# A change to a kernel

A Trainium2 kernel in raw Bass. Each change is traced through the code before it is run; then its result is given, and at the end why.

## The kernel

This version passes the check below. Parts that the changes do not touch are left out, as marked.

~~~python
import concourse.bass as bass
from concourse import mybir
from contextlib import ExitStack
FP32 = mybir.dt.float32
BF16 = mybir.dt.bfloat16
I32 = mybir.dt.int32
ALU = mybir.AluOpType
ACT = mybir.ActivationFunctionType
AXX = mybir.AxisListType.X
P = 128
D = 128
J = 8
# ... lines 13 to 15 left out
GROUP = 2 * P
# ... lines 17 to 19 left out
SUMS = HEADS * HS
STATE = SUMS + HEADS
EPS = 1e-5
# ... lines 23 to 28 stand in the diff
        return
    eng.wait_ge(sem, value)
class Chain:
    def __init__(self, eng, sem):
        self.eng, self.sem, self.base, self.k = eng, sem, 0, 0
# ... lines 34 to 44 left out
    def leave(self, count):
        assert self.k == self.per, f"this loop's body marks {self.k}"
        self.base, self.k = self.fixed + count * self.per, 0
def loop(eng, turns, body, chain=None, per=0):
    body(0)
    with eng.Fori(1, turns - 1) as i:
        if chain:
            chain.enter(i, 1, per)
        body(i)
    if chain:
        chain.leave(turns - 2)
    body(turns - 1)
def slot_turn(i, k, slots=LOADS):
    return STEP // slots * i + k // slots
def loop_chunks(eng, chunks, body, chain=None, per=0):
    def step(i):
# ... lines 61 to 70 stand in the diff
    return None if isinstance(i, int) and i == 0 else (i - 1, STEP - 1)
def gnn_kernel(nc, x, src, dst, edge_attr, We, be, W1, b1, g1, beta1, W2, b2, g2, beta2, eps,
               WL1, WL2, bL2, WL3, out):
    N = x.shape[0]
    E = src.shape[0]
    DE = edge_attr.shape[1]
    CHUNKS = -(-N // CHUNK)
# ... lines 78 to 81 left out
    EDGE_COLS = -(-E // (4 * P)) * 4
    FULL_P = E // EDGE_COLS
    REM = E - FULL_P * EDGE_COLS
    GROUPS = EDGE_COLS // 2
# ... lines 86 to 92 stand in the diff
    def dram(name, cols):
        return nc.dram_tensor(name, (NPAD, cols), FP32, kind="Internal").ap()
    h_t, agg1, agg2 = dram("h", D), dram("agg1", D), dram("agg2", D)
# ... lines 96 to 98 left out
    def chunked(table, rows=P):
        return table.rearrange("(m p j) f -> m p (j f)", p=P, j=J)
    def at(view, m, rows=P):
        if isinstance(m, int):
            return view[m, 0:rows, :]
        return view[bass.ds(m, 1), 0:rows, :].rearrange("a p f -> (a p) f")
    def node_rows(table, m, rows=P):
        if isinstance(m, int):
            v = table[m * CHUNK:m * CHUNK + rows * J, :]
# ... lines 108 to 112 left out
    with ctx:
        ident = sb("ident", [P, P])
# ... lines 115 to 120 left out
        WLT = [sb(f"WLT{n}", [P, D]) for n in range(3)]
# ... lines 122 to 125 left out
        index = sb("index", [P, GROUPS, 4, 2], I32)
        lo_digit = sb("lo_digit", [P, EDGE_COLS])
        hi_digit = sb("hi_digit", [P, EDGE_COLS])
# ... lines 129 to 145 left out
class Turns:
# ... lines 147 to 150 left out
    def wait(self, sem, t):
        self.eng.wait_ge(sem, t + 1 if isinstance(t, int) else self.count)
        self.eng.reg_add(self.count, self.count, 1)
# ... lines 154 to 163 left out
    def sb(self, name, shape, dt=FP32):
        return self.ctx.enter_context(self.nc.sbuf_tensor(f"{self.tag}_{name}", shape, dt))
    def ps(self, name, shape, dt=FP32):
        return self.ctx.enter_context(self.nc.psum_tensor(f"{self.tag}_{name}", shape, dt))
    def sem(self, name):
        self.sems.append(self.nc.alloc_semaphore(f"{self.tag}_{name}"))
        return self.sems[-1]
    def block(self):
        return self.ctx.enter_context(self.nc.Block())
def prepare(nc, g):
    N, E, DE = g["N"], g["E"], g["DE"]
    EC, GROUPS, FULL_P, REM, CHUNKS = g["EDGE_COLS"], g["GROUPS"], g["FULL_P"], g["REM"], g["CHUNKS"]
    keys, index, ident = g["keys"], g["index"], g["ident"]
    with Scope(nc, "prep") as sc:
# ... lines 178 to 187 left out
        later = sc.sb("later", [P, 2 * EC])
# ... lines 189 to 191 left out
        keyb = [sc.sb(f"keyb{s}", [P, 2, P]) for s in range(2)]
# ... lines 193 to 201 left out
        dve_step, wt_ready, keyb_ready, rows_ready, marked = (
            sc.sem(n) for n in ("dve_step", "wt_ready", "keyb_ready", "rows_ready", "marked"))
# ... lines 204 to 234 left out
        def _(act):
            h_v = g["chunked"](g["h_t"])
            act.wait_ge(scale_ready, 1)
            def scale(i, k):
                m, s, l = STEP * i + k, k % 2, k % LOADS
                act.wait_ge(x_in[l], 16 * (slot_turn(i, k) + 1))
                wait(act, stored[s], 16 * slot_turn(i, k, 2))
# ... lines 242 to 265 left out
        def _(pe):
# ... lines 267 to 276 left out
            def rows(i):
                for s in range(2):
# ... lines 279 to 284 left out
                    last.then_inc(rows_ready, 1)
            loop(pe, GROUPS, rows)
        @block.vector
        def _(dve):
            ch = Chain(dve, dve_step)
            dve.wait_ge(params_in, 16 * (NPARAM - 1))
            nc.vector.tensor_scalar(g["gin_scale"][:, :], g["gin_scale"][:, :], 1.0, None, ALU.add).then_inc(scale_ready, 1)
# ... lines 292 to 318 left out
            ch.mark(nc.vector.tensor_copy(g["lo_digit"][:, :], digit[:, 0, :]))
            ch.mark(nc.vector.tensor_tensor(g["hi_digit"][:, :], digit[:, 1, :], digit[:, 2, :], ALU.add))
            def spread(q, s):
                wait(dve, marked, q - 1)
                nc.vector.tensor_scalar(keyb[s][:, :, :],
                                        keys[:, bass.ds(2 * q, 2)].unsqueeze(2).to_broadcast([P, 2, P]), 1.0, None,
                                        ALU.mult).then_inc(keyb_ready, 1)
            def count(i):
                for s in range(2):
# ... lines 328 to 330 left out
                    dve.wait_ge(rows_ready, q + 1)
                    for c in range(2):
                        last = nc.vector.scalar_tensor_tensor(
                            out=mark[s][:, c, :], in0=key_rows[s], scalar=keyb[s][:, c, 0:1],
                            in1=later_mask[:, c, :], op0=ALU.is_equal, op1=ALU.mult,
                            accum_out=later[:, bass.ds(2 * q + c, 1)])
                    last.then_inc(marked, 1)
            spread(0, 0)
            loop(dve, GROUPS, count)
            dve.wait_ge(marked, 2 * GROUPS)
            spare_flat = spare[:, :, :].rearrange("p q c -> p (q c)")
            ch.mark(nc.vector.tensor_scalar(later[:, :], later[:, :], 1.0, None, ALU.min))
            ch.mark(nc.vector.tensor_tensor(own[:, :], spare_flat, keys[:, :], ALU.subtract))
            ch.sync()
            ch.mark(nc.vector.tensor_tensor(own[:, :], own[:, :], later[:, :], ALU.mult))
            ch.sync()
            ch.mark(nc.vector.tensor_tensor(own[:, :], own[:, :], keys[:, :], ALU.add))
            ch.sync()
            own_v = own[:, :].rearrange("p (n q c) -> p n q c", n=2, c=2)
            raw_v = raw[:, :, :].rearrange("p n (q c) -> p n q c", c=2)
            nc.vector.tensor_copy(index[:, :, 0, :], own_v[:, 1, :, :])
# ... lines 352 to 359 stand in the diff
            m = 2 * i + s
            wait(sp, pace, m - 1)
            for table, value in tables:
                sp.dma_start(g["at"](g["chunked"](table), m), value).then_inc(cleared, 16)
    loop(sp, pairs, clear)
    sp.wait_ge(cleared, 16 * len(tables) * 2 * pairs)
def slot_step(i, s, ahead):
    return i + (s + ahead) // 2, (s + ahead) % 2
def degrees_and_first_sum(nc, g):
    DE, EC, GROUPS, EPAIRS = g["DE"], g["EDGE_COLS"], g["GROUPS"], g["EPAIRS"]
    FULL_P, REM, E, NCOLS = g["FULL_P"], g["REM"], g["E"], g["NCOLS"]
    keys, index, ident, x, h_t = g["keys"], g["index"], g["ident"], g["x"], g["h_t"]
    with Scope(nc, "l0") as sc:
        two = range(2)
# ... lines 374 to 384 stand in the diff
        msg = [sc.sb(f"msg{s}", [P, 2, D]) for s in two]
        hot_lo = [sc.sb(f"hot_lo{s}", [P, 2, P], BF16) for s in two]
        hot_hi = [sc.sb(f"hot_hi{s}", [P, 2, NCOLS], BF16) for s in two]
        p_keys = sc.ps("p_keys", [P, 512])
        p_attr = sc.ps("p_attr", [P, 512])
# ... lines 390 to 396 stand in the diff
            sc.sem(n) for n in ("gi_ready", "oi_ready", "keyb_ready", "rows_ready", "eq_ready"))
        attr_now_ready, attrT_psum, attrT_ready, msg_psum, attrT_used, msg_ready = (
            sc.sem(n) for n in ("attr_now_ready", "attrT_psum", "attrT_ready", "msg_psum", "attrT_used", "msg_ready"))
        summed, sums_ready, hot_ready, hot_used, ones_ready, deg_ready, sq_ready = (
# ... lines 401 to 408 stand in the diff
            ea = g["edge_attr"]
            sp.dma_start(attr[0:FULL_P, :, :],
                         ea[0:FULL_P * EC, :].rearrange("(p k) f -> p k f", k=EC)).then_inc(attr_in, 16)
            sp.dma_start(attr[FULL_P:FULL_P + 1, 0:REM, :], ea[FULL_P * EC:E, :][None, :, :]).then_inc(attr_in, 16)
            clear_tables(sp, g, [(g["agg1"], zero[:, :])], cleared, summed, g["PAIRS"])
        @block.gpsimd
        def _(pool):
            nc.gpsimd.memset(zero[:, :], 0.0).then_inc(zero_ready, 1)
            pool.wait_ge(zero_ready, 1)
            nc.gpsimd.memset(attr[96:P, :, :], 0.0).then_inc(attr_zero, 1)
            pool.wait_ge(attr_zero, 1)
# ... lines 420 to 451 stand in the diff
                    last = nc.tensor.matmul(p_keys[:, c * P:(c + 1) * P], keyb[s][:, c, :], ident[:, :],
                                            start=True, stop=True)
                last.then_inc(rows_ready, 1)
                pe.wait_ge(attr_now_ready, t + 1)
                wait(pe, attrT_ready, t)
                for c in two:
# ... lines 458 to 533 stand in the diff
        def _(dve):
            for s in two:
                nc.vector.memset(attr_now[s][:, 2 * DE:DE + P], 0.0)
# ... lines 537 to 574 stand in the diff
            if HI2:
                last = nc.vector.tensor_scalar(g["deg1"][:, 512:NCOLS], p_deg[:, 1, 0:HI2], 1.0, None, ALU.add)
# ... lines 577 to 580 left out
def first_norm(nc, g):
    N, CHUNKS = g["N"], g["CHUNKS"]
    moments, W1T = g["moments"], g["W1T"]
    with Scope(nc, "bn1") as sc:
        two, slots = range(2), range(LOADS)
# ... lines 586 to 604 left out
        def _(sp):
            def load(i, k):
# ... lines 607 to 609 left out
                sp.dma_start(flat(hb[s]), g["at"](aggv, m)).then_inc(h_in[s], 16)
            loop_chunks(sp, CHUNKS, load)
        @block.vector
        def _(dve):
            def add(i, k):
                m, s = STEP * i + k, k % LOADS
                dve.wait_ge(h_in[s], 16 * (slot_turn(i, k) + 1))
# ... lines 617 to 644 left out
        def _(pe):
            def products(i, k):
                m, s = STEP * i + k, k % LOADS
                r = g["rows_of"](m)
                pe.wait_ge(h_in[s], 16 * (slot_turn(i, k) + 1))
                first, final = isinstance(i, int) and m == 0, isinstance(i, int) and m == CHUNKS - 1
# ... lines 651 to 658 left out
            nc.tensor.transpose(p_row[0:1, 0:P], moments[:, D:D + 1], g["ident"][:, :]).then_inc(pe_step, 1)
# ... lines 660 to 675 left out
def mlp(nc, g):
    CHUNKS, LAST = g["CHUNKS"], g["LAST"]
    W1T, W2T, ident = g["W1T"], g["W2T"], g["ident"]
    with Scope(nc, "mlp") as sc:
        two = range(2)
# ... lines 681 to 725 left out
        def _(dve):
            def evacuate(i, k, q):
                u = 2 * (STEP * i + k) + q
                dve.wait_ge(h_used, u + 1)
                wait(dve, z1_ready, u - 1)
                nc.vector.tensor_copy(hT[q][:, :], p_hT[q][:, :]).then_inc(hT_ready, 1)
# ... lines 732 to 742 left out
            def step(i, k):
                for q in two:
                    if next_half(i, k, q):
                        evacuate(*next_half(i, k, q))
                    if half_before(i, k, q):
                        count(*half_before(i, k, q))
# ... lines 749 to 775 left out
            def evacuate(i, k, q):
                u = 2 * (STEP * i + k) + q
                s = k % 2
                act.wait_ge(z2_psum, u + 1)
                if q == 0:
                    wait(act, stored[s], 16 * slot_turn(i, k, 2))
                    wait(act, z2_counted, u - 2)
                nc.scalar.copy(z2[s][:, q * HALF:(q + 1) * HALF], p_z2[q][:, :]).then_inc(z2_ready, 1)
            def step(i, k):
                for q in two:
                    relu(i, k, q)
                    if half_before(i, k, q):
                        evacuate(*half_before(i, k, q))
# ... lines 789 to 819 left out
            def step(i, k):
                for q in two:
                    first(i, k, q)
                    if next_half(i, k, q):
                        turn(*next_half(i, k, q))
                    if half_before(i, k, q):
                        second(*half_before(i, k, q))
# ... lines 827 to 829 left out
class NodeNorm:
# ... lines 831 to 841 left out
        self.step = sc.sem("dve_step")
# ... lines 843 to 845 left out
    def round(self, dve, ch, cur, prev, add_u=None, scale2=None, scale=None):
        nc, st = self.nc, self.stats
        rows = iter(range(J - ACT_ROWS))
# ... lines 849 to 883 left out
        if prev:
            wait(dve, self.stored[ps], 16 * slot_turn(*prev, 2))
# ... lines 886 to 923 left out
    def apply_act(self, act, i, k):
        m, s = STEP * i + k, k % 2
        act.wait_ge(self.scale_ready, m + 1)
        wait(act, self.stored[s], 16 * slot_turn(i, k, 2))
# ... lines 928 to 931 left out
    def store(self, act, i, k, where):
# ... lines 933 to 935 left out
        rows = where.shape[0]
        act.dma_start(where, self.y[s][0:rows, :, :].rearrange("p j f -> p (j f)")).then_inc(self.stored[s], 16)
    def finish(self, act, chunks):
        for s in range(2):
            act.wait_ge(self.stored[s], 8 * chunks)
def flat(b):
    return b[:, :, :].rearrange("p j f -> p (j f)")
def ahead(pairs, i, s):
    return None if isinstance(i, int) and i == pairs - 1 and s == 1 else slot_step(i, s, 1)
def per_node(table, i, k):
    return table[:, bass.ds((STEP * i + k) * J, J)]
def first_layer_out(nc, g):
    CHUNKS, LAST = g["CHUNKS"], g["LAST"]
    with Scope(nc, "out1") as sc:
        two = range(2)
# ... lines 951 to 971 left out
        def _(act):
            def relu(i, k):
                m, s, l = STEP * i + k, k % 2, k % LOADS
                act.wait_ge(z_in[l], 16 * (slot_turn(i, k) + 1))
# ... lines 976 to 978 left out
            def step(i, k):
                b = chunk_before(i, k)
                if next_chunk(CHUNKS, i, k):
                    relu(*next_chunk(CHUNKS, i, k))
                if b:
                    nn.apply_act(act, *b)
                nn.root(act, i, k)
                if b:
                    nn.store(act, *b, g["at"](outv, STEP * b[0] + b[1]))
# ... lines 988 to 994 left out
            def step(i, k):
                m, s = STEP * i + k, k % 2
                pe.wait_ge(r_ready, m + 1)
                wait(pe, nn.u_ready, m - 1)
                for j in range(J):
                    last = nc.tensor.transpose(p_r[s][:, j * D:(j + 1) * D], rb[s][:, j * P:(j + 1) * P],
                                               g["ident"][:, :])
                last.then_inc(turned, 1)
            loop_chunks(pe, CHUNKS, step)
        @block.vector
        def _(dve):
            ch = Chain(dve, nn.step)
            def add(i, k):
                m, s, l = STEP * i + k, k % 2, k % LOADS
                dve.wait_ge(x_in[l], 16 * (slot_turn(i, k) + 1))
                dve.wait_ge(turned, m + 1)
                nn.free_u(dve, m)
                nc.vector.tensor_tensor(flat(nn.u[s]), p_r[s][:, :], xb[l][:, :], ALU.add).then_inc(nn.u_ready, 1)
            def step(i, k):
                prev = chunk_before(i, k)
                nn.round(dve, ch, (i, k), prev, add_u=lambda: add(i, k),
                         scale=per_node(g["norm"], *prev) if prev else None)
            loop_chunks(dve, CHUNKS, step, ch, 8)
            nn.round(dve, ch, None, LAST, scale=per_node(g["norm"], *LAST))
def aggregate(nc, g, tag, table, acc, key_at, gather_kind, owner_kind, clear_state=False):
    EC, GROUPS, EPAIRS = g["EDGE_COLS"], g["GROUPS"], g["EPAIRS"]
# ... lines 1021 to 1035 stand in the diff
        if clear_state:
            fresh = sc.sb("fresh", [P, J, STATE])
            fresh_ready, cleared = sc.sem("fresh_ready"), sc.sem("cleared")
        block = sc.block()
        if clear_state:
            @block.sync
            def _(sp):
                sp.wait_ge(fresh_ready, 1)
                clear_tables(sp, g, [(g["state_t"], flat(fresh))], cleared, summed, g["PAIRS"])
        @block.gpsimd
        def _(pool):
            if clear_state:
# ... lines 1048 to 1139 stand in the diff
    with Scope(nc, "conv_" + tag) as sc:
        two = range(2)
        xb = [sc.sb(f"xb{l}", [P, J, D]) for l in range(LOADS)]
        ab = [sc.sb(f"ab{l}", [P, J, D]) for l in range(LOADS)]
        gb = [sc.sb(f"gb{s}", [P, J, D]) for s in two] if first else None
# ... lines 1145 to 1156 left out
        def _(sp):
            def load(i, k):
                m, l = STEP * i + k, k % LOADS
                wait(sp, v_ready, m - LOADS + 1)
                sp.dma_start(flat(xb[l]), g["at"](xv, m)).then_inc(x_in[l], 16)
                if not first:
                    wait(sp, turned, m - LOADS + 1)
                sp.dma_start(flat(ab[l]), g["at"](av, m)).then_inc(a_in[l], 16)
            loop_chunks(sp, CHUNKS, load)
        @block.gpsimd
        def _(pool):
            def step(i, k):
                m, s, l = STEP * i + k, k % 2, k % LOADS
                pool.wait_ge(x_in[l], 16 * (slot_turn(i, k) + 1))
                if first:
                    pool.wait_ge(a_in[l], 16 * (slot_turn(i, k) + 1))
# ... lines 1173 to 1187 left out
        def _(pe):
            def turn(i, k):
# ... lines 1190 to 1192 left out
                else:
                    pe.wait_ge(a_in[l], 16 * (slot_turn(i, k) + 1))
                wait(pe, gT_ready, m - 1)
                rows = gb[s] if first else ab[l]
                for j in range(J):
                    last = nc.tensor.transpose(p_g[s][:, j * P:(j + 1) * P], rows[:, j, :], g["ident"][:, :])
# ... lines 1199 to 1212 left out
        def _(act):
            def evacuate(i, k):
                m, s = STEP * i + k, k % 2
                act.wait_ge(turned, m + 1)
                wait(act, o_ready, m - 1)
                nc.scalar.copy(gT[s][:, :], p_g[s][:, :]).then_inc(gT_ready, 1)
            def step(i, k):
                b = chunk_before(i, k)
                if next_chunk(CHUNKS, i, k):
                    evacuate(*next_chunk(CHUNKS, i, k))
                if b:
                    nn.apply_act(act, *b)
                nn.root(act, i, k)
                if b:
                    nn.store(act, *b, g["at"](outv, STEP * b[0] + b[1]))
# ... lines 1228 to 1233 left out
        def _(dve):
            ch = Chain(dve, nn.step)
            def add(i, k):
# ... lines 1237 to 1240 left out
                nc.vector.tensor_tensor(flat(nn.u[s]), p_o[s][:, :], flat(vb[s]), ALU.add).then_inc(nn.u_ready, 1)
            def step(i, k):
                prev = chunk_before(i, k)
                nn.round(dve, ch, (i, k), prev, add_u=lambda: add(i, k),
                         scale2=per_node(g["norm2"], i, k) if first else None,
                         scale=per_node(g["norm"], *prev) if first and prev else None)
            loop_chunks(dve, CHUNKS, step, ch, 9 if first else 7)
            nn.round(dve, ch, None, LAST, scale=per_node(g["norm"], *LAST) if first else None)
def attention(nc, g):
    GROUPS, EPAIRS = g["GROUPS"], g["EPAIRS"]
    keys, index, ident, x3_t, state_t, WT = (g[n] for n in ("keys", "index", "ident", "x3_t", "state_t", "WLT"))
    WT = WT[2]
    SCALE = HD ** -0.5
    with Scope(nc, "attn") as sc:
        two = range(2)
        gi = [sc.sb(f"gi{s}", [P, 4], I32) for s in two]
        oi = [sc.sb(f"oi{s}", [P, 4], I32) for s in two]
        keyb = [sc.sb(f"keyb{s}", [P, 2, P]) for s in two]
        eq = [sc.sb(f"eq{s}", [P, 2, GROUP]) for s in two]
# ... lines 1260 to 1274 left out
        p_keys = sc.ps("p_keys", [P, 512])
# ... lines 1276 to 1278 left out
        p_sums = [sc.ps(f"p_sums{s}", [P, 512]) for s in two]
        arrived = [sc.sem(f"arrived{s}") for s in two]
# ... lines 1281 to 1292 left out
        def _(pool):
            gathers, scatters = Turns(pool, sc.tag + "_gathers"), Turns(pool, sc.tag + "_scatters")
            states = Turns(pool, sc.tag + "_states")
            def gather(i, s):
                t = 2 * i + s
                wait(pool, S["turned"], t - 1)
                gathers.wait(S["gi_ready"], t)
                for c in range(4):
                    pool.indirect_dma_start(ends[s][:, c, :], None, x3_t,
                                            bass.IndirectOffsetOnAxis(ap=gi[s][:, c:c + 1], axis=0)
                                            ).then_inc(arrived[s], 16)
# ... lines 1304 to 1365 left out
            def step(i):
                for s in two:
                    back(i, s)
                    if ahead(EPAIRS, i, s):
                        middle(*ahead(EPAIRS, i, s))
                    if second_next(i, s):
                        front(*second_next(i, s))
# ... lines 1373 to 1378 left out
            def front(i, s):
                t = 2 * i + s
                act.wait_ge(S["turned"], t + 1)
                wait(act, S["ft_psum"], t - 1)
                nc.scalar.copy(endsT[s][:, :], p_endsT[:, :]).then_inc(S["endsT_ready"], 1)
                act.wait_ge(S["ft_psum"], t + 1)
                wait(act, S["terms_ready"], t - 1)
                nc.scalar.copy(flat(ft[s]), p_ft[:, :]).then_inc(S["ft_ready"], 1)
# ... lines 1387 to 1414 left out
            def spread(i, s):
                t = 2 * i + s
                wait(dve, S["eq_ready"], t - 1)
                nc.vector.tensor_copy(keyb[s][:, :, :],
                                      keys[:, bass.ds(2 * t, 2)].unsqueeze(2).to_broadcast([P, 2, P])
                                      ).then_inc(S["keyb_ready"], 1)
# ... lines 1421 to 1504 left out
    CHUNKS, LAST = g["CHUNKS"], g["LAST"]
    with Scope(nc, "out4") as sc:
        two = range(2)
# ... lines 1508 to 1529 left out
            def step(i, k):
                m, s, l = STEP * i + k, k % 2, k % LOADS
                pool.wait_ge(inv_ready, m + 1)
                wait(pool, nn.u_ready, m - 1)
                nc.gpsimd.tensor_tensor(
                    mean_ft[s][:, :, :].rearrange("p j (h f) -> p j h f", h=HEADS),
                    sb_[l][:, :, 0:SUMS].rearrange("p j (h f) -> p j h f", h=HEADS)[:, :, :, 0:HD],
                    inv[s][:, :, :].unsqueeze(3).to_broadcast([P, J, HEADS, HD]), ALU.mult
                    ).then_inc(mean_ready, 1)
# ... lines 1539 to 1541 left out
            def step(i, k):
                b = chunk_before(i, k)
                if b:
                    nn.apply_act(act, *b)
                nn.root(act, i, k)
                if b:
                    nn.store(act, *b, g["node_rows"](g["out"], STEP * b[0] + b[1], P))
# ... lines 1549 to 1572 left out
            def step(i, k):
                if next_chunk(CHUNKS, i, k):
                    invert(*next_chunk(CHUNKS, i, k))
                nn.round(dve, ch, (i, k), chunk_before(i, k), add_u=lambda: add(i, k))
# ... lines 1577 to 1599 left out
~~~

## The check

Each version is built for the chip and then run in the instruction-level simulator with its race detector on. The run must end, and the outputs must be finite and agree with the reference within bounds. A version can fail by a data race, a semaphore race, a deadlock, NaN or inf, wrong values, a read of memory that it has not written, or a refusal by the build. The simulator fills memory that was never written with NaN and refuses most reads of bytes that still belong to an earlier tile.

## Change 1, to the kernel above

~~~diff
--- before.py
+++ after.py
@@ -23,6 +23,7 @@
 LOWEST = -3.0e38
 STEP = 14
 LOADS = 7
+LEAD = 4
 ACT_ROWS = 5
 def wait(eng, sem, value):
     if isinstance(value, int) and value <= 0:
@@ -61,10 +62,12 @@
         for k in range(STEP):
             body(i, k)
     loop(eng, chunks // STEP, step, chain, per * STEP)
+def later(chunks, i, k, n):
+    if k + n < STEP:
+        return i, k + n
+    return None if isinstance(i, int) and i == chunks // STEP - 1 else (i + 1, k + n - STEP)
 def next_chunk(chunks, i, k):
-    if k + 1 < STEP:
-        return i, k + 1
-    return None if isinstance(i, int) and i == chunks // STEP - 1 else (i + 1, 0)
+    return later(chunks, i, k, 1)
 def chunk_before(i, k):
     if k:
         return i, k - 1
@@ -86,7 +89,7 @@
     EPAIRS = GROUPS // 2
     NCOLS = CHUNKS * J
     assert CHUNKS % 2 == 0 and (N - (CHUNKS - 1) * CHUNK) % J == 0 and N + GROUP < NPAD
-    assert CHUNKS % STEP == 0 and CHUNKS // STEP > 2 and EPAIRS > 2 and GROUPS >= CHUNKS
+    assert CHUNKS % STEP == 0 and CHUNKS // STEP > 2 and GROUPS % STEP == 0 and EPAIRS > 2 and GROUPS >= CHUNKS
     ctx = ExitStack()
     def sb(name, shape, dt=FP32):
         return ctx.enter_context(nc.sbuf_tensor(name, shape, dt))
@@ -352,8 +355,6 @@
             nc.vector.tensor_copy(index[:, :, 1, :], raw_v[:, 0, :, :])
             nc.vector.tensor_copy(index[:, :, 2, :], raw_v[:, 1, :, :])
             nc.vector.tensor_copy(index[:, :, 3, :], own_v[:, 0, :, :])
-def gathered(i, s, lag=0):
-    return 32 * (i + 1 - lag)
 def clear_tables(sp, g, tables, cleared, pace, pairs):
     def clear(i):
         for s in range(2):
@@ -374,11 +375,11 @@
         zero = sc.sb("zero", [P, W])
         attr = sc.sb("attr", [P, EC, DE])
         columns = sc.sb("columns", [P, max(NCOLS, P)])
-        gi = [sc.sb(f"gi{s}", [P, 2], I32) for s in two]
+        gi = [sc.sb(f"gi{r}", [P, 2], I32) for r in range(LOADS)]
         oi = [sc.sb(f"oi{s}", [P, 2], I32) for s in two]
         keyb = [sc.sb(f"keyb{s}", [P, 2, P]) for s in two]
         eq = [sc.sb(f"eq{s}", [P, 2, GROUP]) for s in two]
-        rows = [sc.sb(f"rows{s}", [P, 2, D]) for s in two]
+        rows = [sc.sb(f"rows{r}", [P, 2, D]) for r in range(LOADS)]
         sums = [sc.sb(f"sums{s}", [P, 2, D]) for s in two]
         attr_now = [sc.sb(f"attr_now{s}", [P, 2 * DE + P - DE]) for s in two]
         attrT = [sc.sb(f"attrT{s}", [DE + 1, 2, P]) for s in two]
@@ -390,7 +391,7 @@
         p_sums = [sc.ps(f"p_sums{s}", [P, 512]) for s in two]
         p_msg = [sc.ps(f"p_msg{s}", [P, 512]) for s in two]
         p_deg = sc.ps("p_deg", [P, 2, 512])
-        arrived = [sc.sem(f"arrived{s}") for s in two]
+        arrived = [sc.sem(f"arrived{r}") for r in range(LOADS)]
         attr_in, cols_ready, attr_zero, zero_ready, added, cleared = (
             sc.sem(n) for n in ("attr_in", "cols_ready", "attr_zero", "zero_ready", "added", "cleared"))
         gi_ready, oi_ready, keyb_ready, rows_ready, eq_ready = (
@@ -401,8 +402,6 @@
             sc.sem(n) for n in ("summed", "sums_ready", "hot_ready", "hot_used", "ones_ready", "deg_ready", "sq_ready"))
         block = sc.block()
         HI2 = NCOLS - 512 if NCOLS > 512 else 0
-        def last_pair(i):
-            return isinstance(i, int) and i == EPAIRS - 1
         @block.sync
         def _(sp):
             sp.wait_ge(attr_zero, 1)
@@ -420,32 +419,32 @@
             nc.gpsimd.iota(columns[:, :], pattern=[[1, max(NCOLS, P)]], base=0, channel_multiplier=0,
                            allow_small_or_imprecise_dtypes=True).then_inc(cols_ready, 1)
             gathers, scatters = Turns(pool, sc.tag + "_gathers"), Turns(pool, sc.tag + "_scatters")
-            def gather(i, s):
-                t = 2 * i + s
-                wait(pool, msg_psum, t - 1)
+            def gather(i, k):
+                t, r = STEP * i + k, k % LOADS
+                wait(pool, msg_psum, t - LOADS + 1)
                 gathers.wait(gi_ready, t)
                 for c in two:
-                    pool.indirect_dma_start(rows[s][:, c, :], None, x,
-                                            bass.IndirectOffsetOnAxis(ap=gi[s][:, c:c + 1], axis=0)
-                                            ).then_inc(arrived[s], 16)
-            def step(i):
-                for s in two:
-                    t = 2 * i + s
-                    if not (last_pair(i) and s == 1):
-                        gather(*slot_step(i, s, 1))
-                    pool.wait_ge(oi_ready, t + 1)
-                    wait(pool, added, 32 * t)
-                    scatters.wait(sums_ready, t)
-                    for c in two:
-                        pool.indirect_dma_start(h_t, bass.IndirectOffsetOnAxis(ap=oi[s][:, c:c + 1], axis=0),
-                                                sums[s][:, c, :], None, compute_op=ALU.add).then_inc(added, 16)
-            gather(0, 0)
-            loop(pool, EPAIRS, step)
+                    pool.indirect_dma_start(rows[r][:, c, :], None, x,
+                                            bass.IndirectOffsetOnAxis(ap=gi[r][:, c:c + 1], axis=0)
+                                            ).then_inc(arrived[r], 16)
+            def step(i, k):
+                t, s = STEP * i + k, k % 2
+                if later(GROUPS, i, k, LEAD):
+                    gather(*later(GROUPS, i, k, LEAD))
+                pool.wait_ge(oi_ready, t + 1)
+                wait(pool, added, 32 * t)
+                scatters.wait(sums_ready, t)
+                for c in two:
+                    pool.indirect_dma_start(h_t, bass.IndirectOffsetOnAxis(ap=oi[s][:, c:c + 1], axis=0),
+                                            sums[s][:, c, :], None, compute_op=ALU.add).then_inc(added, 16)
+            for k in range(LEAD):
+                gather(0, k)
+            loop_chunks(pool, GROUPS, step)
             pool.wait_ge(added, 32 * GROUPS)
         @block.tensor
         def _(pe):
-            def front(i, s):
-                t = 2 * i + s
+            def front(i, k):
+                t, s = STEP * i + k, k % 2
                 pe.wait_ge(keyb_ready, t + 1)
                 wait(pe, eq_ready, t)
                 for c in two:
@@ -458,76 +457,75 @@
                     last = nc.tensor.transpose(p_attr[:, c * P:(c + 1) * P], attr_now[s][:, c * DE:c * DE + P],
                                                ident[:, :])
                 last.then_inc(attrT_psum, 1)
-            def project(i, s):
-                t = 2 * i + s
+            def project(i, k):
+                t, s = STEP * i + k, k % 2
                 pe.wait_ge(attrT_ready, t + 1)
                 wait(pe, msg_ready, t - 1)
                 for c in two:
                     last = nc.tensor.matmul(p_msg[s][:, c * D:(c + 1) * D], attrT[s][:, c, :], g["WeT"][:, :],
                                             start=(c == 0), stop=False, skip_group_check=True)
                 last.then_inc(attrT_used, 1)
-            def step(i):
-                for s in two:
-                    t = 2 * i + s
-                    if not (last_pair(i) and s == 1):
-                        front(*slot_step(i, s, 1))
-                    pe.wait_ge(arrived[s], gathered(i, s))
-                    last = nc.tensor.matmul(p_msg[s][:, 0:2 * D], ident[:, :], flat(rows[s]), start=False, stop=True,
-                                            skip_group_check=True)
-                    last.then_inc(msg_psum, 1)
-                    pe.wait_ge(hot_ready, t + 1)
-                    for c in two:
-                        first, final = isinstance(i, int) and t == 0 and c == 0, last_pair(i) and s == 1 and c == 1
-                        last = nc.tensor.matmul(p_deg[:, 0, 0:min(NCOLS, 512)], hot_lo[s][:, c, :],
-                                                hot_hi[s][:, c, 0:min(NCOLS, 512)], start=first, stop=final)
-                        if HI2:
-                            last = nc.tensor.matmul(p_deg[:, 1, 0:HI2], hot_lo[s][:, c, :],
-                                                    hot_hi[s][:, c, 512:NCOLS], start=first, stop=final)
-                    last.then_inc(hot_used, 1)
-                    pe.wait_ge(eq_ready, t + 1)
-                    pe.wait_ge(msg_ready, t + 1)
-                    wait(pe, sums_ready, t - 1)
-                    for c in two:
-                        for k in two:
-                            last = nc.tensor.matmul(p_sums[s][:, c * D:(c + 1) * D], eq[s][:, k, c * P:(c + 1) * P],
-                                                    msg[s][:, k, :], start=(k == 0), stop=(k == 1))
-                    last.then_inc(summed, 1)
-                    if not (last_pair(i) and s == 1):
-                        project(*slot_step(i, s, 1))
+            def step(i, k):
+                t, s, r = STEP * i + k, k % 2, k % LOADS
+                if next_chunk(GROUPS, i, k):
+                    front(*next_chunk(GROUPS, i, k))
+                pe.wait_ge(arrived[r], 32 * (slot_turn(i, k) + 1))
+                last = nc.tensor.matmul(p_msg[s][:, 0:2 * D], ident[:, :], flat(rows[r]), start=False, stop=True,
+                                        skip_group_check=True)
+                last.then_inc(msg_psum, 1)
+                pe.wait_ge(hot_ready, t + 1)
+                for c in two:
+                    first = isinstance(i, int) and t == 0 and c == 0
+                    final = isinstance(i, int) and t == GROUPS - 1 and c == 1
+                    last = nc.tensor.matmul(p_deg[:, 0, 0:min(NCOLS, 512)], hot_lo[s][:, c, :],
+                                            hot_hi[s][:, c, 0:min(NCOLS, 512)], start=first, stop=final)
+                    if HI2:
+                        last = nc.tensor.matmul(p_deg[:, 1, 0:HI2], hot_lo[s][:, c, :],
+                                                hot_hi[s][:, c, 512:NCOLS], start=first, stop=final)
+                last.then_inc(hot_used, 1)
+                pe.wait_ge(eq_ready, t + 1)
+                pe.wait_ge(msg_ready, t + 1)
+                wait(pe, sums_ready, t - 1)
+                for c in two:
+                    for k in two:
+                        last = nc.tensor.matmul(p_sums[s][:, c * D:(c + 1) * D], eq[s][:, k, c * P:(c + 1) * P],
+                                                msg[s][:, k, :], start=(k == 0), stop=(k == 1))
+                last.then_inc(summed, 1)
+                if next_chunk(GROUPS, i, k):
+                    project(*next_chunk(GROUPS, i, k))
             pe.wait_ge(ones_ready, 1)
             front(0, 0)
             project(0, 0)
-            loop(pe, EPAIRS, step)
+            loop_chunks(pe, GROUPS, step)
         @block.scalar
         def _(act):
-            def pick(i, s):
-                t = 2 * i + s
+            def pick(i, k):
+                t, s = STEP * i + k, k % 2
                 wait(act, attrT_psum, t - 1)
                 nc.scalar.copy(attr_now[s][:, 0:2 * DE].rearrange("p (c f) -> p c f", c=2),
                                attr[:, bass.ds(2 * t, 2), :]).then_inc(attr_now_ready, 1)
-            def evacuate(i, s):
-                t = 2 * i + s
+            def evacuate(i, k):
+                t, s = STEP * i + k, k % 2
                 act.wait_ge(attrT_psum, t + 1)
                 wait(act, attrT_used, t - 1)
                 nc.scalar.copy(attrT[s][0:DE, :, :].rearrange("p c e -> p (c e)"), p_attr[0:DE, 0:GROUP]
                                ).then_inc(attrT_ready, 1)
-            def step(i):
-                for s in two:
-                    t = 2 * i + s
-                    if not (last_pair(i) and s == 1):
-                        pick(*slot_step(i, s, 1))
-                        evacuate(*slot_step(i, s, 1))
-                    act.wait_ge(msg_psum, t + 1)
-                    wait(act, summed, t - 1)
-                    nc.scalar.activation(flat(msg[s]), p_msg[s][:, 0:2 * D], ACT.Relu).then_inc(msg_ready, 1)
-                    act.wait_ge(summed, t + 1)
-                    wait(act, added, 32 * (t - 1))
-                    nc.scalar.copy(sums[s][:, :, :].rearrange("p c f -> p (c f)"), p_sums[s][:, 0:2 * D]
-                                   ).then_inc(sums_ready, 1)
+            def step(i, k):
+                t, s = STEP * i + k, k % 2
+                if next_chunk(GROUPS, i, k):
+                    pick(*next_chunk(GROUPS, i, k))
+                    evacuate(*next_chunk(GROUPS, i, k))
+                act.wait_ge(msg_psum, t + 1)
+                wait(act, summed, t - 1)
+                nc.scalar.activation(flat(msg[s]), p_msg[s][:, 0:2 * D], ACT.Relu).then_inc(msg_ready, 1)
+                act.wait_ge(summed, t + 1)
+                wait(act, added, 32 * (t - 1))
+                nc.scalar.copy(sums[s][:, :, :].rearrange("p c f -> p (c f)"), p_sums[s][:, 0:2 * D]
+                               ).then_inc(sums_ready, 1)
             act.wait_ge(attr_in, 32)
             pick(0, 0)
             evacuate(0, 0)
-            loop(act, EPAIRS, step)
+            loop_chunks(act, GROUPS, step)
             act.wait_ge(deg_ready, 1)
             nc.scalar.activation(g["norm"][:, :], g["deg1"][:, :], ACT.Sqrt).then_inc(sq_ready, 1)
         @block.vector
@@ -537,38 +535,43 @@
                 last = nc.vector.memset(attrT[s][DE:DE + 1, :, :], 1.0)
             last.then_inc(ones_ready, 1)
             dve.wait_ge(cols_ready, 1)
-            def front(i, s):
-                t = 2 * i + s
-                wait(dve, arrived[s], gathered(i, s, 1))
-                nc.vector.tensor_scalar(gi[s][:, :], index[:, bass.ds(t, 1), 2, :].rearrange("p a c -> p (a c)"), 1.0, None, ALU.mult
+            def gather_index(i, k):
+                t, r = STEP * i + k, k % LOADS
+                wait(dve, arrived[r], 32 * slot_turn(i, k))
+                nc.vector.tensor_scalar(gi[r][:, :], index[:, bass.ds(t, 1), 2, :].rearrange("p a c -> p (a c)"), 1.0, None, ALU.mult
                                       ).then_inc(gi_ready, 1)
+            def spread_keys(i, k):
+                t, s = STEP * i + k, k % 2
                 wait(dve, eq_ready, t - 1)
                 nc.vector.tensor_copy(keyb[s][:, :, :],
                                       keys[:, bass.ds(2 * t, 2)].unsqueeze(2).to_broadcast([P, 2, P])
                                       ).then_inc(keyb_ready, 1)
-            def step(i):
-                for s in two:
-                    t = 2 * i + s
-                    if not (last_pair(i) and s == 1):
-                        front(*slot_step(i, s, 1))
-                    dve.wait_ge(rows_ready, t + 1)
-                    wait(dve, summed, t - 1)
-                    for c in two:
-                        last = nc.vector.tensor_scalar(eq[s][:, c, :], p_keys[:, 0:GROUP], keyb[s][:, c, 0:1], None,
-                                                       ALU.is_equal)
-                    last.then_inc(eq_ready, 1)
-                    wait(dve, added, 32 * (t - 1))
-                    nc.vector.tensor_scalar(oi[s][:, :], index[:, bass.ds(t, 1), 3, :].rearrange("p a c -> p (a c)"), 1.0, None, ALU.mult
-                                          ).then_inc(oi_ready, 1)
-                    wait(dve, hot_used, t - 1)
-                    for c in two:
-                        nc.vector.tensor_scalar(hot_lo[s][:, c, :], columns[:, 0:P],
-                                                g["lo_digit"][:, bass.ds(2 * t + c, 1)], None, ALU.is_equal)
-                        last = nc.vector.tensor_scalar(hot_hi[s][:, c, :], columns[:, 0:NCOLS],
-                                                       g["hi_digit"][:, bass.ds(2 * t + c, 1)], None, ALU.is_equal)
-                    last.then_inc(hot_ready, 1)
-            front(0, 0)
-            loop(dve, EPAIRS, step)
+            def step(i, k):
+                t, s = STEP * i + k, k % 2
+                if later(GROUPS, i, k, LEAD):
+                    gather_index(*later(GROUPS, i, k, LEAD))
+                if next_chunk(GROUPS, i, k):
+                    spread_keys(*next_chunk(GROUPS, i, k))
+                dve.wait_ge(rows_ready, t + 1)
+                wait(dve, summed, t - 1)
+                for c in two:
+                    last = nc.vector.tensor_scalar(eq[s][:, c, :], p_keys[:, 0:GROUP], keyb[s][:, c, 0:1], None,
+                                                   ALU.is_equal)
+                last.then_inc(eq_ready, 1)
+                wait(dve, added, 32 * (t - 1))
+                nc.vector.tensor_scalar(oi[s][:, :], index[:, bass.ds(t, 1), 3, :].rearrange("p a c -> p (a c)"), 1.0, None, ALU.mult
+                                      ).then_inc(oi_ready, 1)
+                wait(dve, hot_used, t - 1)
+                for c in two:
+                    nc.vector.tensor_scalar(hot_lo[s][:, c, :], columns[:, 0:P],
+                                            g["lo_digit"][:, bass.ds(2 * t + c, 1)], None, ALU.is_equal)
+                    last = nc.vector.tensor_scalar(hot_hi[s][:, c, :], columns[:, 0:NCOLS],
+                                                   g["hi_digit"][:, bass.ds(2 * t + c, 1)], None, ALU.is_equal)
+                last.then_inc(hot_ready, 1)
+            for k in range(LEAD):
+                gather_index(0, k)
+            spread_keys(0, 0)
+            loop_chunks(dve, GROUPS, step)
             dve.wait_ge(hot_used, GROUPS)
             last = nc.vector.tensor_scalar(g["deg1"][:, 0:min(NCOLS, 512)], p_deg[:, 0, 0:min(NCOLS, 512)], 1.0, None,
                                            ALU.add)
@@ -1021,15 +1024,15 @@
     keys, index, ident = g["keys"], g["index"], g["ident"]
     with Scope(nc, "sum_" + tag) as sc:
         two = range(2)
-        gi = [sc.sb(f"gi{s}", [P, 2], I32) for s in two]
+        gi = [sc.sb(f"gi{r}", [P, 2], I32) for r in range(LOADS)]
         oi = [sc.sb(f"oi{s}", [P, 2], I32) for s in two]
         keyb = [sc.sb(f"keyb{s}", [P, 2, P]) for s in two]
         eq = [sc.sb(f"eq{s}", [P, 2, GROUP]) for s in two]
-        rows = [sc.sb(f"rows{s}", [P, 2, D]) for s in two]
+        rows = [sc.sb(f"rows{r}", [P, 2, D]) for r in range(LOADS)]
         sums = [sc.sb(f"sums{s}", [P, 2, D]) for s in two]
         p_keys = [sc.ps(f"p_keys{s}", [P, 512]) for s in two]
         p_sums = [sc.ps(f"p_sums{s}", [P, 512]) for s in two]
-        arrived = [sc.sem(f"arrived{s}") for s in two]
+        arrived = [sc.sem(f"arrived{r}") for r in range(LOADS)]
         added, gi_ready, oi_ready, keyb_ready, rows_ready, eq_ready, summed, sums_ready = (
             sc.sem(n) for n in ("added", "gi_ready", "oi_ready", "keyb_ready", "rows_ready", "eq_ready", "summed",
                                 "sums_ready"))
@@ -1048,92 +1051,95 @@
                 nc.gpsimd.memset(fresh[:, :, 0:SUMS], 0.0)
                 nc.gpsimd.memset(fresh[:, :, SUMS:STATE], LOWEST).then_inc(fresh_ready, 1)
             gathers, scatters = Turns(pool, sc.tag + "_gathers"), Turns(pool, sc.tag + "_scatters")
-            def gather(i, s):
-                t = 2 * i + s
-                wait(pool, summed, t - 1)
+            def gather(i, k):
+                t, r = STEP * i + k, k % LOADS
+                wait(pool, summed, t - LOADS + 1)
                 gathers.wait(gi_ready, t)
                 for c in two:
-                    pool.indirect_dma_start(rows[s][:, c, :], None, table,
-                                            bass.IndirectOffsetOnAxis(ap=gi[s][:, c:c + 1], axis=0)
-                                            ).then_inc(arrived[s], 16)
-            def step(i):
-                for s in two:
-                    t = 2 * i + s
-                    if ahead(EPAIRS, i, s):
-                        gather(*ahead(EPAIRS, i, s))
-                    pool.wait_ge(oi_ready, t + 1)
-                    wait(pool, added, 32 * t)
-                    scatters.wait(sums_ready, t)
-                    for c in two:
-                        pool.indirect_dma_start(acc, bass.IndirectOffsetOnAxis(ap=oi[s][:, c:c + 1], axis=0),
-                                                sums[s][:, c, :], None, compute_op=ALU.add).then_inc(added, 16)
-            gather(0, 0)
-            loop(pool, EPAIRS, step)
+                    pool.indirect_dma_start(rows[r][:, c, :], None, table,
+                                            bass.IndirectOffsetOnAxis(ap=gi[r][:, c:c + 1], axis=0)
+                                            ).then_inc(arrived[r], 16)
+            def step(i, k):
+                t, s = STEP * i + k, k % 2
+                if later(GROUPS, i, k, LEAD):
+                    gather(*later(GROUPS, i, k, LEAD))
+                pool.wait_ge(oi_ready, t + 1)
+                wait(pool, added, 32 * t)
+                scatters.wait(sums_ready, t)
+                for c in two:
+                    pool.indirect_dma_start(acc, bass.IndirectOffsetOnAxis(ap=oi[s][:, c:c + 1], axis=0),
+                                            sums[s][:, c, :], None, compute_op=ALU.add).then_inc(added, 16)
+            for k in range(LEAD):
+                gather(0, k)
+            loop_chunks(pool, GROUPS, step)
             pool.wait_ge(added, 32 * GROUPS)
         @block.tensor
         def _(pe):
-            def spread(i, s):
-                t = 2 * i + s
+            def spread(i, k):
+                t, s = STEP * i + k, k % 2
                 pe.wait_ge(keyb_ready, t + 1)
                 wait(pe, eq_ready, t - 1)
                 for c in two:
                     last = nc.tensor.matmul(p_keys[s][:, c * P:(c + 1) * P], keyb[s][:, c, :], ident[:, :],
                                             start=True, stop=True)
                 last.then_inc(rows_ready, 1)
-            def step(i):
-                for s in two:
-                    t = 2 * i + s
-                    if ahead(EPAIRS, i, s):
-                        spread(*ahead(EPAIRS, i, s))
-                    pe.wait_ge(eq_ready, t + 1)
-                    pe.wait_ge(arrived[s], gathered(i, s))
-                    wait(pe, sums_ready, t - 1)
-                    for c in two:
-                        for k in two:
-                            last = nc.tensor.matmul(p_sums[s][:, c * D:(c + 1) * D], eq[s][:, k, c * P:(c + 1) * P],
-                                                    rows[s][:, k, :], start=(k == 0), stop=(k == 1))
-                    last.then_inc(summed, 1)
+            def step(i, k):
+                t, s, r = STEP * i + k, k % 2, k % LOADS
+                if next_chunk(GROUPS, i, k):
+                    spread(*next_chunk(GROUPS, i, k))
+                pe.wait_ge(eq_ready, t + 1)
+                pe.wait_ge(arrived[r], 32 * (slot_turn(i, k) + 1))
+                wait(pe, sums_ready, t - 1)
+                for c in two:
+                    for k in two:
+                        last = nc.tensor.matmul(p_sums[s][:, c * D:(c + 1) * D], eq[s][:, k, c * P:(c + 1) * P],
+                                                rows[r][:, k, :], start=(k == 0), stop=(k == 1))
+                last.then_inc(summed, 1)
             spread(0, 0)
-            loop(pe, EPAIRS, step)
+            loop_chunks(pe, GROUPS, step)
         @block.scalar
         def _(act):
-            def step(i):
-                for s in two:
-                    t = 2 * i + s
-                    act.wait_ge(summed, t + 1)
-                    wait(act, added, 32 * (t - 1))
-                    nc.scalar.copy(sums[s][:, :, :].rearrange("p c f -> p (c f)"), p_sums[s][:, 0:2 * D]
-                                   ).then_inc(sums_ready, 1)
-            loop(act, EPAIRS, step)
+            def step(i, k):
+                t, s = STEP * i + k, k % 2
+                act.wait_ge(summed, t + 1)
+                wait(act, added, 32 * (t - 1))
+                nc.scalar.copy(sums[s][:, :, :].rearrange("p c f -> p (c f)"), p_sums[s][:, 0:2 * D]
+                               ).then_inc(sums_ready, 1)
+            loop_chunks(act, GROUPS, step)
         @block.vector
         def _(dve):
-            def front(i, s):
-                t = 2 * i + s
-                wait(dve, arrived[s], gathered(i, s, 1))
-                nc.vector.tensor_scalar(gi[s][:, :],
+            def gather_index(i, k):
+                t, r = STEP * i + k, k % LOADS
+                wait(dve, arrived[r], 32 * slot_turn(i, k))
+                nc.vector.tensor_scalar(gi[r][:, :],
                                       index[:, bass.ds(t, 1), gather_kind, :].rearrange("p a c -> p (a c)"), 1.0, None, ALU.mult
                                       ).then_inc(gi_ready, 1)
+            def spread_keys(i, k):
+                t, s = STEP * i + k, k % 2
                 wait(dve, eq_ready, t - 1)
                 nc.vector.tensor_copy(keyb[s][:, :, :],
                                       keys[:, bass.ds(2 * t + key_at, 2)].unsqueeze(2).to_broadcast([P, 2, P])
                                       ).then_inc(keyb_ready, 1)
-            def step(i):
-                for s in two:
-                    t = 2 * i + s
-                    if ahead(EPAIRS, i, s):
-                        front(*ahead(EPAIRS, i, s))
-                    dve.wait_ge(rows_ready, t + 1)
-                    wait(dve, summed, t - 1)
-                    for c in two:
-                        last = nc.vector.tensor_scalar(eq[s][:, c, :], p_keys[s][:, 0:GROUP], keyb[s][:, c, 0:1], None,
-                                                       ALU.is_equal)
-                    last.then_inc(eq_ready, 1)
-                    wait(dve, added, 32 * (t - 1))
-                    nc.vector.tensor_scalar(oi[s][:, :],
-                                          index[:, bass.ds(t, 1), owner_kind, :].rearrange("p a c -> p (a c)"), 1.0, None, ALU.mult
-                                          ).then_inc(oi_ready, 1)
-            front(0, 0)
-            loop(dve, EPAIRS, step)
+            def step(i, k):
+                t, s = STEP * i + k, k % 2
+                if later(GROUPS, i, k, LEAD):
+                    gather_index(*later(GROUPS, i, k, LEAD))
+                if next_chunk(GROUPS, i, k):
+                    spread_keys(*next_chunk(GROUPS, i, k))
+                dve.wait_ge(rows_ready, t + 1)
+                wait(dve, summed, t - 1)
+                for c in two:
+                    last = nc.vector.tensor_scalar(eq[s][:, c, :], p_keys[s][:, 0:GROUP], keyb[s][:, c, 0:1], None,
+                                                   ALU.is_equal)
+                last.then_inc(eq_ready, 1)
+                wait(dve, added, 32 * (t - 1))
+                nc.vector.tensor_scalar(oi[s][:, :],
+                                      index[:, bass.ds(t, 1), owner_kind, :].rearrange("p a c -> p (a c)"), 1.0, None, ALU.mult
+                                      ).then_inc(oi_ready, 1)
+            for k in range(LEAD):
+                gather_index(0, k)
+            spread_keys(0, 0)
+            loop_chunks(dve, GROUPS, step)
 def convolve(nc, g, tag, table, acc, result, WT):
     CHUNKS, LAST = g["CHUNKS"], g["LAST"]
     first = tag == "l1"
~~~

### Trace

**Step 1. The hunks in order.**
- Constants: `LEAD = 4` is added.
- Helpers: a module-level `later(chunks, i, k, n)` is added, and `next_chunk` becomes `later(..., 1)`.
- `gnn_kernel`: the assertion gains `GROUPS % STEP == 0`.
- `gathered` is removed.
- `degrees_and_first_sum`, storage: `gi`, `rows` and `arrived` grow from 2 to 7. `last_pair` goes.
- Pool: `gather(i, k)` uses slot `k % 7` and runs 4 groups ahead. The loop becomes `loop_chunks(pool, GROUPS, step)`.
- PE: `front`, `project` and `step` take `(i, k)`, and the `arrived` wait becomes `32 * (slot_turn(i, k) + 1)`.
- ACT: the same conversion of `pick`, `evacuate` and `step`.
- DVE: `front` is split into `gather_index` (4 ahead) and `spread_keys` (1 ahead).
- `aggregate`: the same storage, pool, PE, ACT and DVE conversions. `p_keys` has two banks here.

**Step 2. The new name `later`.** `prepare` has `later = sc.sb("later", [P, 2 * EC])`, a local. Does it shadow a call? The printed lines of `prepare` only index it. `next_chunk` resolves `later` at module level, so the local does not reach it.

**Step 3. `later` by hand.** For `(0, 0)` and n=4 it gives `(0, 4)`. For `(0, 10)` it gives `(1, 0)`, group 14. In the last turn, k=10..13 gives `None`. The prologue issues groups 0..3, and the steps then issue 4..GROUPS-1, each once. Inside the Fori, i is at least 1, so no register value used by these waits is negative.

**Step 4. Slots of the 7-deep ring.** `slot_turn(i, k)` is 2*i + k//7. Group 7 uses r=0: DVE waits for `arrived[0]` at 32*1 before rewriting `gi[0]`, so the two gathers of group 0 have landed. The pool waits for `msg_psum` at 7-7+1 = 1, so PE has finished reading `rows[0]`. Group 14 is `(1, 0)`: the DVE wait is 64 and `msg_psum` is 8. PE waits 32*(turn+1) for its own pair. Could the next pair on `arrived[r]` fill an earlier count? Gather t+7 follows `msg_psum` >= t+1, and PE raised that only after its wait on the full count of group t. Each wait asks for the full 32 of a turn, in line with the Trainium skill's DMA page, where only the full increment says that the data landed. The ring is sound.

**Step 5. The gather count on the pool.** `gathers.wait(gi_ready, t)` uses t+1 or a register advanced by one per call. Calls occur in order t = 0, 1, 2, ..., so the two agree, provided that the register starts at 1. The initial value is in a left-out line.

**Step 6. Space.** Five more `rows` of 2*128*4 = 1024 bytes make 5120 bytes per partition, plus five 8-byte `gi` tiles. The total cannot be formed, since DE is not printed. PSUM does not change.

**Step 7. The assertion.** GROUPS follows from E, which is not printed, so `GROUPS % STEP == 0` cannot be evaluated here. No printed line contradicts it.

**Step 8. PE `step(i, k)` in the first layer.** The old body had `for k in two` as the only k, with slots named by s. Now k is the step's parameter. The body runs, in order:
- `front(*next_chunk(GROUPS, i, k))`
- the `rows[r]` matmul and the degree matmuls
- `for c in two:` / `for k in two:` / `last = nc.tensor.matmul(p_sums[s]... eq[s][:, k, ...], msg[s][:, k, :] ...)`
- `if next_chunk(GROUPS, i, k): project(*next_chunk(GROUPS, i, k))`

Is k still the step index at the last line? `for k in two` rebinds the same Python local and leaves k = 1. The values t, s and r were computed before and survive. The final call does not: `next_chunk(GROUPS, i, 1)` returns `(i, 2)` in every one of the 14 steps.

**Step 9. Follow step (0, 0).** The right call would be `project(0, 1)`. The emitted one is `project(0, 2)`: t = 2, s = 0, and its first instruction is `pe.wait_ge(attrT_ready, 3)`.

Who raises `attrT_ready`? Only ACT's `evacuate`, once per group.
- ACT prologue: `pick(0, 0)`, `evacuate(0, 0)`: the count is 1. PE's prologue `front(0, 0)` supplied `attrT_psum` 1.
- ACT step (0, 0): `pick(0, 1)`, then `evacuate(0, 1)` waits for `attrT_psum` >= 2. PE's `front(0, 1)` at the start of step (0, 0) supplies it. The count is 2. ACT then does `msg` after `msg_psum` >= 1 and `sums` after `summed` >= 1, both raised by PE before the bad wait.
- ACT step (0, 1): `pick(0, 2)` waits for `attrT_psum` >= 1, which is met. `evacuate(0, 2)` waits for `attrT_psum` >= 3.

`attrT_psum` 3 comes from PE's `front(0, 2)`, emitted at the start of PE step (0, 1), after the blocked `project(0, 2)` in PE's stream. PE waits for `attrT_ready` 3, ACT waits for `attrT_psum` 3, and each is the other's only source. The cycle is closed.

**Step 10. Can anything break the cycle?** Another increment of `attrT_ready` would be needed. The printed ACT code has only that `then_inc`, and no other engine raises it. The wait is an immediate 3, so the skip for values <= 0 does not apply. PE executes its waits in program order, so the later `front` cannot pass it. The stop does not depend on timing.

**Step 11. Does an earlier failure come first in this scope?** Up to the bad wait PE has used `p_msg[0]` after `project(0, 0)`, with `start=(c == 0)` opening that bank and the identity matmul adding `rows[0]`. The `hot_ready`, `eq_ready` and `msg_ready` waits at 1 are all met: DVE's step (0, 0) does `gather_index(0, 4)` with a wait of 0, skipped, then `spread_keys(0, 1)`, then `eq`. No read of unwritten data is seen before the stop.

**Step 12. The same pattern in `aggregate`.** PE's `step` there also has `for k in two`, yet its `spread(*next_chunk(...))` comes before the loop and nothing uses k afterwards. `loop_chunks` supplies a fresh k on each call. Its ring, with `summed` at t-6 guarding `rows[r]`, follows the pattern of step 4. ACT, DVE and pool bodies rebind only c.

**Step 13. Weighing.** The ring of seven slots and the lead of four hold. The rebound k in the first layer's PE step is certain on every schedule and stops PE in its first step, before any wrong projection could be stored. The unseen assertion value and the space total are smaller doubts. The forecast is a deadlock between PE on `attrT_ready` >= 3 and ACT on `attrT_psum` >= 3.

Verdict before the run: it deadlocks (chance of passing: 2 in 100).

### Result

The version deadlocked.

~~~text
DeadlockException: Deadlock detected!
simulate(): machine quiescent with 5 timeline(s) still parked — deadlock:
  Core 0: PE waits for ACT, ACT waits for PE.
  The program has branches, so an instruction said to be still to come may never run.
  Core 0: PE is stuck at I-1754 (EventSemaphore, just before kernel.py:465): l0_attrT_ready (Sem120) is 2 and must be >= 3. ACT I-2886 (TensorCopy, kernel.py:511) would add 1, but comes 1 instruction after I-2885, where ACT is stuck; 39 more instructions would add to it.
  Core 0: ACT is stuck at I-2885 (EventSemaphore, just before kernel.py:511): l0_attrT_psum (Sem119) is 2 and must be >= 3. PE I-1764 (Matmult, kernel.py:457) would add 1, but comes 8 instructions after I-1754, where PE is stuck; 39 more instructions would add to it.
  Core 0: SP is stuck at I-29467 (FusedRegOps, just before kernel.py:364): l0_summed (Sem124) is 1 and must be >= 2. PE I-1777 (Matmult, kernel.py:491) would add 1, but comes 18 instructions after I-1754, where PE is stuck; 40 more instructions would add to it.
  Core 0: DVE is stuck at I-3552 (EventSemaphore, just before kernel.py:558): l0_rows_ready (Sem116) is 2 and must be >= 3. PE I-1760 (Matmult, kernel.py:451) would add 1, but comes 5 instructions after I-1754, where PE is stuck; 39 more instructions would add to it.
  Core 0: PL is stuck at I-910 (RegisterMove, just before kernel.py:438): l0_sums_ready (Sem125) is 1 and must be >= 2. ACT I-2890 (TensorCopy, kernel.py:523) would add 1, but comes 3 instructions after I-2885, where ACT is stuck; 40 more instructions would add to it.
~~~

## Trying a fix

Steps 8 and 9 found it. PE's I-1754, before line 465, is the misdirected `project(0, 2)`, wanting `l0_attrT_ready` 3 with 2 present; ACT's I-2885 wants `l0_attrT_psum` 3, due from PE's later I-1764. SP, DVE and PL only follow. In `aggregate` the rebound `k` goes unread afterwards.

~~~diff
--- before.py
+++ after.py
@@ -488,7 +488,7 @@
                 wait(pe, sums_ready, t - 1)
                 for c in two:
-                    for k in two:
-                        last = nc.tensor.matmul(p_sums[s][:, c * D:(c + 1) * D], eq[s][:, k, c * P:(c + 1) * P],
-                                                msg[s][:, k, :], start=(k == 0), stop=(k == 1))
+                    for b in two:
+                        last = nc.tensor.matmul(p_sums[s][:, c * D:(c + 1) * D], eq[s][:, b, c * P:(c + 1) * P],
+                                                msg[s][:, b, :], start=(b == 0), stop=(b == 1))
                 last.then_inc(summed, 1)
                 if next_chunk(GROUPS, i, k):
~~~

With `b` as the inner index, `k` survives to `project(*next_chunk(GROUPS, i, k))`, so step (0, 0) projects group 1, whose `attrT_ready` 2 is already present, and the last step projects nothing. The patch adds no storage or count. The run reached simulation, so the assertion and the space total held. Later turns of the seven-slot ring and `aggregate` have not run; their waits balance on paper, leaving a small risk from left-out lines. Chance of passing: 91 in 100.

The patched version passed the check.

The pass confirms that the renamed inner index cures the fault: the conversion, the four-group lead and the seven-slot rings ran to the end in the simulator with the race detector on, though the patched version was not run on a chip. It adds no wait and gives up nothing of the change. `aggregate` keeps its own `for k in two:`, harmless while nothing reads `k` after it; a rename there would guard later edits.

## Why change 1 failed

The deciding rule is Python's: a `for` target shares the function's local with a parameter of the same name, so the inner loop's last value is what a later call reads. The older body was protected because its steps were indexed by `s`, so its inner `k` overwrote nothing.

A chip (not run) would hang too: by the code each wait precedes the other's only source, and the Trainium skill's page on debugging hangs lists unsatisfiable semaphore waits as a cause.

The trace in hindsight. The forecast was right, and by the real cause. Steps 8 and 9 decided it and hold. Recounted: group 14 gives 32*2 = 64 and 14-7+1 = 8; five new `rows` take 5120 bytes. Step 5 rested on a left-out register start, step 6 on an unprinted total and step 7 on an unprinted GROUPS. The version was built and simulated, so the assertion held and the space sufficed. The deadlocked run stops in the first turn and does not test the reuse of the seven slots; the patched version, which keeps the ring, passed and so supports steps 4 and 5.

To carry over. When a loop body is converted so that its index becomes a function parameter, check every inner `for` for the same name, and recompute each later use of that name with the value the inner loop leaves behind.
